# Tail of the cross-attention: five score banks for the last unit, regrouped PV runs, and an earlier token transpose

A Trainium2 kernel in raw Bass, reviewed for correctness before it was run.

## The reference

~~~python
import numpy as np
import jax
import jax.numpy as jnp
def _softmax(x, axis=-1):
    return jax.nn.softmax(x, axis=axis)
def _gelu(x):
    return jax.nn.gelu(x, approximate=True)
def _silu(x):
    return jax.nn.silu(x)
def _sigmoid(x):
    return jax.nn.sigmoid(x)
def _layernorm(x, axis=-1, eps=1e-05):
    m = jnp.mean(x, axis=axis, keepdims=True)
    v = jnp.var(x, axis=axis, keepdims=True)
    return (x - m) / jnp.sqrt(v + eps)
def _scatter_add(tgt, idx, src, axis=0):
    return tgt.at[idx].add(src)
def _segment_sum(src, seg, n):
    return jax.ops.segment_sum(src, seg, n)
kernel_name = 'mk_flamingo_gated_d1_seqx_r8_7691e2'
def setup_inputs(seed: int=0):
    np.random.seed(seed)
    _w = jnp.asarray
    def _rec_inputs():
        import jax
        import jax.numpy as jnp
        _rk = jax.random.key(seed)
        x = -0.0002928 + 1 * jax.random.normal(jax.random.fold_in(_rk, 1), (8, 56, 128), jnp.float32)
        _lenS = 56 - jax.random.randint(jax.random.fold_in(_rk, 7), (8,), 0, max(1, 56 // 4) + 1, jnp.int32)
        _lenS2 = 1500 - jax.random.randint(jax.random.fold_in(_rk, 8), (8,), 0, max(1, 1500 // 4) + 1, jnp.int32)
        _ctx_1024P = jax.random.normal(jax.random.fold_in(_rk, 11), (8, 16, 128), jnp.float32)
        _ctx_1024c = jax.random.dirichlet(jax.random.fold_in(_rk, 511), 0.3 * jnp.ones((16,), jnp.float32), (8, 1500))
        _ctx_1024t = jnp.einsum('bsk,bkd->bsd', _ctx_1024c, _ctx_1024P)
        _ctx_1024t = _ctx_1024t * jax.lax.rsqrt(jnp.mean(jnp.square(_ctx_1024t)) + 1e-12) * 0.953939
        ctx_1024 = 2.81802e-05 + 1.00001 * (_ctx_1024t + 0.3 * jax.random.normal(jax.random.fold_in(_rk, 611), (8, 1500, 128), jnp.float32))
        _g = jax.random.normal(jax.random.fold_in(_rk, 9001), (2, 1), jnp.float32)
        _g = jnp.sign(_g) * jnp.maximum(jnp.abs(_g), 1.0) + (_g == 0) * 1.0
        g_xattn = _g[0]
        g_ffn = _g[1]
        return (x, ctx_1024, g_xattn, g_ffn)
    x, ctx_1024, g_xattn, g_ffn = _rec_inputs()
    def _L0_xattn_setup():
        import jax, jax.numpy as jnp
        import numpy as np
        D_MODEL = 128
        N_HEADS = 16
        HEAD_DIM = D_MODEL // N_HEADS
        key = jax.random.key(seed)
        k1, k2, k3, k4, k5, k6 = jax.random.split(key, 6)
        B, T_q, T_kv = (4, 128, 512)
        s = 1.0 / np.sqrt(D_MODEL)
        return {'query': jax.random.normal(k1, (B, T_q, D_MODEL), dtype=jnp.float32), 'kv_source': jax.random.normal(k2, (B, T_kv, D_MODEL), dtype=jnp.float32), 'w_q': jax.random.normal(k3, (D_MODEL, D_MODEL), dtype=jnp.float32) * s, 'w_k': jax.random.normal(k4, (D_MODEL, D_MODEL), dtype=jnp.float32) * s, 'w_v': jax.random.normal(k5, (D_MODEL, D_MODEL), dtype=jnp.float32) * s, 'w_o': jax.random.normal(k6, (D_MODEL, D_MODEL), dtype=jnp.float32) * s}
    _L0_xattn_all = _L0_xattn_setup()
    _L0_xattn_in = {k: v for k, v in _L0_xattn_all.items() if k in ('w_q', 'w_k', 'w_v', 'w_o')}
    del _L0_xattn_all
    def _L0_ffn_setup():
        import jax, jax.numpy as jnp
        import numpy as np
        H = 128
        F = 512
        E = 8
        TOP_K = 2
        B, S = (1, 256)
        key = jax.random.key(seed)
        k0, k1, k2, k3 = jax.random.split(key, 4)
        hidden_states = jax.random.normal(k0, (B, S, H), dtype=jnp.float32)
        gate_w = jax.random.normal(k1, (E, H), dtype=jnp.float32) * 0.02
        gate_up_w = jax.random.normal(k2, (E, 2 * F, H), dtype=jnp.float32) * 0.02
        down_w = jax.random.normal(k3, (E, H, F), dtype=jnp.float32) * 0.02
        return {'hidden_states': hidden_states, 'gate_w': gate_w, 'gate_up_w': gate_up_w, 'down_w': down_w}
    _L0_ffn_all = _L0_ffn_setup()
    _L0_ffn_in = {k: v for k, v in _L0_ffn_all.items() if k in ('gate_w', 'gate_up_w', 'down_w')}
    del _L0_ffn_all
    return {'x': x, 'ctx_1024': ctx_1024, 'g_xattn': g_xattn, 'g_ffn': g_ffn, 'L0_xattn_w_q': _L0_xattn_in['w_q'], 'L0_xattn_w_k': _L0_xattn_in['w_k'], 'L0_xattn_w_v': _L0_xattn_in['w_v'], 'L0_xattn_w_o': _L0_xattn_in['w_o'], 'L0_ffn_gate_w': _L0_ffn_in['gate_w'], 'L0_ffn_gate_up_w': _L0_ffn_in['gate_up_w'], 'L0_ffn_down_w': _L0_ffn_in['down_w']}
def reference(x, ctx_1024, g_xattn, g_ffn, L0_xattn_w_q, L0_xattn_w_k, L0_xattn_w_v, L0_xattn_w_o, L0_ffn_gate_w, L0_ffn_gate_up_w, L0_ffn_down_w):
    import jax
    import jax.numpy as jnp
    def _L0_xattn_ref(query, kv_source, w_q, w_k, w_v, w_o):
        import jax, jax.numpy as jnp
        import numpy as np
        D_MODEL = 128
        N_HEADS = 16
        HEAD_DIM = D_MODEL // N_HEADS
        B, T_q, _ = query.shape
        T_kv = kv_source.shape[1]
        q = (query @ w_q.T).reshape(B, T_q, N_HEADS, HEAD_DIM)
        k = (kv_source @ w_k.T).reshape(B, T_kv, N_HEADS, HEAD_DIM)
        v = (kv_source @ w_v.T).reshape(B, T_kv, N_HEADS, HEAD_DIM)
        scale = HEAD_DIM ** (-0.5)
        attn = jax.nn.softmax(jnp.einsum('bqhd,bkhd->bhqk', q, k) * scale, axis=-1)
        out = jnp.einsum('bhqk,bkhd->bqhd', attn, v).reshape(B, T_q, D_MODEL)
        return out @ w_o.T
    def _L0_ffn_ref(hidden_states, gate_w, gate_up_w, down_w):
        import jax, jax.numpy as jnp
        import numpy as np
        H = 128
        F = 512
        E = 8
        TOP_K = 2
        B, S = (1, 256)
        b, s, h = hidden_states.shape
        x = hidden_states.reshape(-1, h)
        router_logits = x @ gate_w.T
        probs = jax.nn.softmax(router_logits.astype(jnp.float32), axis=-1)
        topw, sel = jax.lax.top_k(probs, TOP_K)
        topw = topw / jnp.sum(topw, axis=-1, keepdims=True)
        topw = topw.astype(x.dtype)
        combine = jnp.sum(jax.nn.one_hot(sel, E, dtype=x.dtype) * topw[..., None], axis=1)
        gu = jnp.einsum('th,efh->etf', x, gate_up_w)
        gate, up = (gu[..., :F], gu[..., F:])
        hact = up * jax.nn.gelu(gate, approximate=False)
        expert_out = jnp.einsum('etf,ehf->eth', hact, down_w)
        out = jnp.einsum('eth,te->th', expert_out, combine)
        return out.reshape(b, s, h)
    x = x + jnp.tanh(g_xattn[0]) * _L0_xattn_ref(_layernorm(x, axis=-1), ctx_1024, L0_xattn_w_q, L0_xattn_w_k, L0_xattn_w_v, L0_xattn_w_o)
    x = x + jnp.tanh(g_ffn[0]) * _L0_ffn_ref(_layernorm(x, axis=-1), L0_ffn_gate_w, L0_ffn_gate_up_w, L0_ffn_down_w)
    return x
_drawn_inputs = setup_inputs
def setup_inputs(seed=0):
    import zlib
    import numpy as np
    out = dict(_drawn_inputs(seed))
    spreads = {}
    factors = {'L0_ffn_gate_w': 8.0, 'L0_ffn_gate_up_w': 7.562, 'L0_ffn_down_w': 7.538}
    for name, (base, spread) in spreads.items():
        noise = np.random.default_rng([zlib.crc32(name.encode()), seed]).standard_normal(out[name].shape)
        drawn = base * np.exp(spread * noise) if base else spread * noise
        out[name] = jnp.asarray(drawn.astype(out[name].dtype))
    for name, factor in factors.items():
        out[name] = (out[name] * factor).astype(out[name].dtype)
    return out
~~~

## The kernel before

This version passed the check below.

Parts that the change does not touch are left out, as marked.

~~~python
from contextlib import ExitStack
import concourse.bass as bass
from concourse import mybir
B, TQ, D = 8, 56, 128
TK = 1500
H, HD = 16, 8
E, F = 8, 512
EPS = 1e-5
SCALE = HD ** -0.5
TOK = B * TQ
NR = 4
RT = TOK // NR
KT = -(-TK // 128)
LAST = TK - 128 * (KT - 1)
KPAD = 128 * KT
NCH = 3
CK = 512
PARTS = [(0, CK), (CK, TK - CK)]
G, GC = 4, 4 * TQ
NP, PC = 8, 2 * TQ
SC = H * TQ
VP = 17
VW = VP * (NP - 1) + 32
HP = NP // 2
MR = 96
KR = MR + 2 * HP
MOVES = 16 * 3
NU = 2 * B
RUN = 6
RUNS = KT // RUN
LAST_RUN = 4
LAST_RUNS = KT // LAST_RUN
DEN, LATER, ROWS_BANK = 6, 10, 1
PV_ALL = RUNS * (NU - 2) + 2 * LAST_RUNS
FIRST_EXP = 3
FIRST_NORM = 3
UM = NCH * HP
AHEAD = 3
RING = UM + 3
RING0 = UM + AHEAD
TAIL = 10
NB = 3
FT = F // 128
OWN = (NR - 1) * RT
LOGITS_MADE, COMB_MADE = 9, 18
ROWS = 128
# ... lines 47 to 54 left out
def flamingo_block(nc, x, ctxT, g_attn, g_ffn, wqT, wkT, wvT, wo, gwT, guT, dnT, out):
    f32, f32r = mybir.dt.float32, mybir.dt.float32r
    ALU, ACT, AX = mybir.AluOpType, mybir.ActivationFunctionType, mybir.AxisListType
    with ExitStack() as stack:
        def sb(name, shape, dt=f32):
            return stack.enter_context(nc.sbuf_tensor(name, shape, dt))
        def pb(name, shape):
            return stack.enter_context(nc.psum_tensor(name, shape, f32))
        def sem(name):
            return stack.enter_context(nc.semaphore(name))
# ... lines 65 to 117 left out
        GATE, UP, DOWN = range(3)
# ... lines 119 to 131 left out
        q_full = [k_full[64:MR, CK * (g - 1):CK * (g - 1) + TOK] for g in (2, 3)]
        score_ps = pb("score_ps", [128, 3, 512])
        max_ps = pb("max_ps", [128, 3, 512])
        o_ps = pb("o_ps", [128, 512])
        misc_ps = pb("misc_ps", [128, 512])
        q_banks = [max_ps[:, 0, :], max_ps[:, 1, :], o_ps[:, :], misc_ps[:, :]]
        token_banks = [misc_ps[:, D * r:D * r + D] for r in range(NR)]
        xT_ps = max_ps[:, 1, :]
        gate_banks = [score_ps[:, 0, :], score_ps[:, 1, :]]
        up_banks = [score_ps[:, 2, :], misc_ps[:, :], max_ps[:, 2, :]]
        first_banks = [gate_banks + [up_banks[0], o_ps[:, :]], up_banks[1:3] + gate_banks]
        out_banks = gate_banks + up_banks[0:2]
        x_loaded, wo_loaded, ffn_loaded, g_loaded = map(sem, ("x_loaded", "wo_loaded", "ffn_loaded", "g_loaded"))
        wk_loaded, wq_loaded, wv_loaded = map(sem, ("wk_loaded", "wq_loaded", "wv_loaded"))
        ctx_begun = [sem("ctx_begun0"), sem("ctx_begun1")]
        ctx_loaded = [sem("ctx_loaded0"), sem("ctx_loaded1")]
        kx_begun = [sem("kx_begun0"), sem("kx_begun1")]
        kx_loaded = [[sem(f"kx_loaded{u}{g}") for g in range(2)] for u in range(4)]
        consts, mask_ready, cleared, pool_step = map(sem, ("consts", "mask_ready", "cleared", "pool_step"))
        scratch_ready = sem("scratch_ready")
        var_ready, rstd_ready, xn_ready, xT_done, xT_saved = map(sem, ("var_ready", "rstd_ready", "xn_ready", "xT_done", "xT_saved"))
        q_done, q_high_saved, q_low_saved, q_full_saved, q_rest_saved = map(
            sem, ("q_done", "q_high_saved", "q_low_saved", "q_full_saved", "q_rest_saved"))
        k_done, k_saved, k_low_saved = map(sem, ("k_done", "k_saved", "k_low_saved"))
        v_done, v_saved = map(sem, ("v_done", "v_saved"))
# ... lines 157 to 177 left out
        def batch(i, par):
            return 2 * i + par
        def unit(i, par, h):
            return 4 * i + 2 * par + h
        def ring(u, k):
            return RING0 + RING * u + k
        def ahead(i, par, h, k):
# ... lines 185 to 255 left out
        def _(pool):
# ... lines 257 to 324 left out
            serial(nc.gpsimd.memset(combT[:, :].bitcast(f32), 0.0))
            def normalise(i, par, h, turn=RING + DEN):
                u = unit(i, par, h)
                half = "p (s c) -> p s c"
                pool.wait_ge(max_taken, ring(u, turn) + 1)
                nc.gpsimd.tensor_tensor(o_norm[:, i, 2 * h:2 * h + 2, par, :],
                                        o_sb[:, PC * h:PC * h + PC].rearrange(half, s=2),
                                        inv_den[:, PC * h:PC * h + PC].rearrange(half, s=2), ALU.mult
                                        ).then_inc(o_norm_ready, 1)
            def body(i, par):
                b = batch(i, par)
                pool.wait_ge(scores_done, KT * 2 * b + 1)
                stage(b + 1, 1 - par, 1)
                k_rest(b + 2, par, 0)
                pool.wait_ge(scores_done, KT * (2 * b + 1))
                stage(b + 2, par, 0)
                k_rest(b + 2, par, 1)
# ... lines 342 to 344 left out
            with pool.Fori(0, B // 2 - 1) as i:
                body(i, 0)
                body(i, 1)
            pool.wait_ge(scores_done, KT * (NU - 4) + 1)
            stage(B - 1, 1, 1)
            normalise(3, 0, 0)
            def weights_rest(kind, e, par, made):
                pool.wait_ge(weights_high, made)
                nc.gpsimd.tensor_tensor(weight_parts[:, kind, par, 1, :], weights_of(kind, e),
                                        weight_parts[:, kind, par, 0, :].bitcast(f32), ALU.subtract
                                        ).then_inc(weights_low, 1)
            def split_weights(kind, e, made):
                nc.gpsimd.tensor_copy(weight_parts[:, kind, e, 0, :], weights_of(kind, e)).then_inc(weights_high, 1)
                weights_rest(kind, e, e, made)
            def select(e, par):
                nc.gpsimd.tensor_copy(expert_now[:, par, :], bc(row_mask[:, e].unsqueeze(1), [ROWS, 128])).then_inc(select_ready, 1)
            pool.wait_ge(ffn_loaded, 16 * (1 + 2 * E))
            pool.wait_ge(scores_done, KT * (NU - 2))
            split_weights(GATE, 0, 1)
            normalise(3, 0, 1, RING + LAST_RUN)
            pool.wait_ge(nm_step, 3 * NU)
            split_weights(GATE, 1, 2)
            pool.wait_ge(var_ready, 2)
            nc.gpsimd.tensor_tensor(rstd[:, 0:NR - 1], var_eps[:, 0:NR - 1], minus_half[:, 0:NR - 1], ALU.pow
                                    ).then_inc(rstd_ready, 1)
            pool.wait_ge(xn_ready, 2 * NR - 1)
            split_weights(UP, 0, 3)
            split_weights(DOWN, 0, 4)
            normalise(3, 1, 0, TAIL)
            pool.wait_ge(var_ready, 3)
            nc.gpsimd.tensor_tensor(rstd[:, NR - 1:NR], var_eps[:, NR - 1:NR], minus_half[:, NR - 1:NR], ALU.pow
                                    ).then_inc(rstd_ready, 1)
# ... lines 377 to 398 left out
        def _(act):
            act.dma_start(wk_sb[:, :], wkT).then_inc(wk_loaded, 16)
            act.dma_start(wq_sb[:, :, :], wqT).then_inc(wq_loaded, 16)
            act.dma_start(wv_sb[:, :], wvT).then_inc(wv_loaded, 16)
            act.wait_ge(scratch_ready, 1)
            nc.scalar.activation(scratch[:, :], scratch[:, :], ACT.Exp).then_inc(exp_done, FIRST_EXP)
            def k_copy(b, par, n, bank, whole=True):
                start, size = chunk(n)
                act.wait_ge(k_done, NCH * b + n + 1)
                nc.scalar.activation(k_high[:, par, start:start + size], bank[:, 0:size], ACT.Copy
                                     ).then_inc(k_saved, 1 if whole else 2)
                if whole:
                    nc.scalar.activation(k_full[:, start:start + size], bank[:, 0:size], ACT.Copy).then_inc(k_saved, 1)
            def keys_moved(i, par):
                for h in range(2):
                    for g in range(2):
                        act.wait_ge(kx_loaded[2 * par + h][g], MOVES * (i + 1))
            def v_copy(b, par, n):
                act.wait_ge(v_done, 3 * b + n + 1)
                dst = v_sb[:, par, 4 * n:4 * n + 4, 0:VP * NP].rearrange("k t (p c) -> k t p c", p=NP)[:, :, :, 0:16]
                src = misc_ps[:, :].rearrange("k (t p c) -> k t p c", t=4, p=NP)
                nc.scalar.activation(dst, src, ACT.Copy).then_inc(v_saved, 1)
            def exp_tile(i, par, h, t):
                act.wait_ge(scores_done, KT * unit(i, par, h) + t + 1)
                nc.scalar.activation(probs[:, (KT * h + t) % 8, :], score_ps[:, t % 3, 0:SC // 2],
                                     ACT.Exp, scale=SCALE).then_inc(exp_done, 1)
            def o_copy(i, par, h, attended=None):
                u = unit(i, par, h)
                act.wait_ge(o_norm_ready, u + FIRST_NORM - 1)
                act.wait_ge(pv_done, RUNS * (u + 1) if attended is None else attended)
                nc.scalar.activation(o_sb[:, PC * h:PC * h + PC], o_ps[:, PC * h:PC * h + PC], ACT.Copy
                                     ).then_inc(o_saved, 1)
            def q_copy(g):
                act.wait_ge(q_done, g + 1)
                nc.scalar.activation(q_parts[:, g, :], q_banks[g][0:MR, 0:TOK], ACT.Copy).then_inc(q_high_saved, 1)
            k_copy(0, 0, 0, score_ps[:, 0, :], whole=False)
            act.wait_ge(xT_done, 1)
            nc.scalar.activation(xnT[:, :], misc_ps[:, 0:TOK], ACT.Copy).then_inc(xT_saved, 1)
            k_copy(0, 0, 1, score_ps[:, 1, :], whole=False)
            q_copy(0)
# ... lines 439 to 442 left out
            for g in (2, 3):
                nc.scalar.activation(q_full[g - 2], q_banks[g][64:MR, 0:TOK], ACT.Copy).then_inc(q_full_saved, 1)
            act.wait_ge(cleared, 2)
            for n in range(NCH):
                v_copy(0, 0, n)
            act.wait_ge(g_loaded, 32)
            nc.scalar.activation(tanh_g[:, :], gates[:, :], ACT.Tanh).then_inc(tanh_ready, 1)
            act.wait_ge(q_rest_saved, 2)
            for n in range(NCH):
                k_copy(1, 1, n, score_ps[:, n, :])
            v_copy(1, 1, 0)
            def evacuate(i, par, h, c):
# ... lines 455 to 457 left out
                elif h == 1 and c == 2:
                    act.wait_ge(pv_done, RUNS * (2 * b + 1) + 1)
                    v_copy(b + 2, par, 0)
                else:
                    if h == 0 and c == 0:
                        keys_moved(i, par)
                        act.wait_ge(k_low_saved, NCH * (b + 2))
                    k_copy(b + 2, par, 2 if h else c // 2, misc_ps)
            def attention(i, par, h, jobs=(evacuate, evacuate, evacuate)):
# ... lines 467 to 476 left out
                o_copy(i, par, h)
            def last_values(i, par, h, c):
                v_copy(B - 1, 1, 1 + c)
            with act.Fori(0, B // 2 - 1) as i:
                attention(i, 0, 0)
                attention(i, 0, 1)
                attention(i, 1, 0)
                attention(i, 1, 1)
            attention(3, 0, 0, jobs=(last_values, last_values, None))
            attention(3, 0, 1, jobs=(None, None, None))
            for t in range(KT):
                exp_tile(3, 1, 0, t)
            for t in range(KT):
                exp_tile(3, 1, 1, t)
                if t == 2:
                    o_copy(3, 1, 0, PV_ALL - LAST_RUNS)
            o_copy(3, 1, 1, PV_ALL)
            act.wait_ge(xT_done, 2)
            nc.scalar.activation(xnT[:, 0:OWN], xT_ps[:, 0:OWN], ACT.Copy).then_inc(xT_saved, 1)
            nc.scalar.activation(x_high[:, 0:OWN], xT_ps[:, 0:OWN], ACT.Copy).then_inc(xT_saved, 1)
            def weights_copy(kind, e, par):
                nc.scalar.activation(weight_parts[:, kind, par, 0, :], weights_of(kind, e), ACT.Copy).then_inc(weights_high, 1)
            def gelu(e, par, j, banks=gate_banks):
                act.wait_ge(gate_done, FT * e + j + 1)
                nc.scalar.activation(gelu_sb[:, par, j, :], banks[j % len(banks)][:, 0:TOK], ACT.Gelu).then_inc(gelu_ready, 1)
            act.wait_ge(ffn_loaded, 16 * (1 + 2 * E))
            act.wait_ge(xT_done, 3)
            nc.scalar.activation(xnT[:, OWN:TOK], xT_ps[:, OWN:TOK], ACT.Copy).then_inc(xT_saved, 1)
            nc.scalar.activation(x_high[:, OWN:TOK], xT_ps[:, OWN:TOK], ACT.Copy).then_inc(xT_saved, 1)
            act.wait_ge(router_step, LOGITS_MADE)
            nc.scalar.activation(pr[:, :, :], logits[:, :, :], ACT.Exp).then_inc(logits_exp, 1)
            nc.scalar.activation(scratch[:, :], tanh_g[:, 0:1], ACT.Gelu)
            act.wait_ge(pv_done, PV_ALL)
            for e in range(2):
                for j in range(FT):
                    gelu(e, e, j, first_banks[e])
            weights_copy(GATE, 2, 0)
            act.wait_ge(combT_done, 1)
            nc.scalar.activation(combT[0:2 * E, :], max_ps[0:2 * E, 1, 0:TOK], ACT.Copy).then_inc(combT_saved, 1)
            def expert(i, par, split_down=True, split_gate=True):
                e = batch(i, par)
                def hact_copy(j):
                    act.wait_ge(hact_full, FT * e + j + 1)
                    nc.scalar.activation(hact_parts[:, j, 0, :], hact[:, j, :], ACT.Copy).then_inc(hact_high, 1)
                if split_down:
                    act.wait_ge(up_done, FT * e + 1)
                    weights_copy(DOWN, e + 1, 1 - par)
                hact_copy(0)
# ... lines 525 to 540 left out
            expert(2, 1, split_down=False, split_gate=False)
            act.wait_ge(down_done, E * FT)
            nc.scalar.activation(yT, o_ps[:, 0:TOK], ACT.Copy).then_inc(y_saved, 1)
        @block.vector
        def _(dve):
            ln = [0]
            def layer_norm(src, turn, first, end, between=None):
                for r in range(first, end):
                    nc.vector.bn_stats(stats[:, r, :], src[:, r, :]).then_inc(ln_step, 1)
# ... lines 550 to 560 left out
                for r in range(first, end):
                    nc.vector.tensor_scalar(xn[:, r, :], src[:, r, :], mean_var[:, r, 0:1], rstd[:, r:r + 1],
                                            ALU.subtract, ALU.mult).then_inc(xn_ready, 1)
            def attended(turn, first, end, between=None):
                for r in range(first, end):
                    dve.wait_ge(wo_done, r + 1)
# ... lines 567 to 570 left out
            def k_rest(b, n, bank):
                start, size = chunk(n)
                dve.wait_ge(k_saved, 2 * (NCH * b + n + 1))
                nc.vector.tensor_tensor(k_low[:, 0, start:start + size], bank[:, 0:size],
                                        k_high[:, 0, start:start + size].bitcast(f32), ALU.subtract
                                        ).then_inc(k_low_saved, 1)
            def take_max(turn, bank, n, first=False, turns=1):
                p, c = max_product(n, first)
                size = chunk(c)[1]
                dve.wait_ge(max_done, turn + 1)
                nc.vector.reduce_max(part_max[:, p, c:c + 1], max_ps[0:PC, bank, 0:size],
                                     AX.X).then_inc(max_taken, turns)
            def negate_max(v, taken):
                dve.wait_ge(max_taken, taken)
                nc.vector.tensor_reduce(neg_max[:, :], part_max[:, :, :], AX.X, ALU.max, negate=True).then_inc(nm_step, 1)
                dve.wait_ge(nm_step, 3 * v + 1)
# ... lines 587 to 590 left out
                dve.wait_ge(nm_step, 3 * v + 3)
            def max_rows(v, bank, par, h):
                dve.wait_ge(rows_done, v + 1)
                dst = qx[MR:KR, par, 2 * h:2 * h + 2, :].rearrange("r g (p c) -> r (g p) c", p=2)
                full = [2 * HP, HP, PC]
                nc.vector.tensor_tensor(dst, bc(max_ps[0:2 * HP, bank, 0:PC].unsqueeze(1), full),
                                        bc(pair_mask[:, :].unsqueeze(2), full), ALU.mult).then_inc(rows_made, 1)
            def invert(u, h, turn, bank):
                dve.wait_ge(o_norm_ready, u + FIRST_NORM - 1)
                dve.wait_ge(max_done, turn + 1)
                nc.vector.reciprocal(inv_den[:, PC * h:PC * h + PC], max_ps[:, bank, 0:PC]).then_inc(max_taken, 1)
            nc.vector.memset(blank, 0.0).then_inc(blank_ready, 1)
            nc.vector.memset(scratch[:, :], 0.0).then_inc(scratch_ready, 1)
            nc.vector.memset(ctx_sb[:, 0, TK:KPAD], 0.0).then_inc(o_norm_ready, 1)
            nc.vector.memset(ctx_sb[:, 1, TK:KPAD], 0.0).then_inc(o_norm_ready, FIRST_NORM - 1)
            nc.vector.memset(o_sb[:, PC:2 * PC], 1.0).then_inc(o_saved, 1)
            values = v_sb[:, :, :, 0:VP * NP].rearrange("k a t (p c) -> k (a t) p c", p=NP)
            nc.vector.memset(values[:, :, :, VP - 1:VP], 1.0).then_inc(cleared, 1)
# ... lines 609 to 635 left out
            def attention(i, par, h):
                u = unit(i, par, h)
                for n in range(RUN):
                    take_max(ring(u, n), n % 3, AHEAD + n)
                invert(u - 1, 1 - h, ring(u, DEN), DEN % 3)
                for n in range(RUN + AHEAD, UM):
                    take_max(ring(u, n - 2), (n - 2) % 3, n)
                negate_max(u + 1, ring(u, LATER))
                for n in range(AHEAD):
                    take_max(ring(u, LATER + n), (LATER + n) % 3, n, turns=3 if n == AHEAD - 1 else 1)
                max_rows(u + 1, ROWS_BANK, *ahead(i, par, h, 1)[1:])
            def last_but_one(u):
                for n in range(LAST_RUN):
                    take_max(ring(u, n), n % 3, AHEAD + n)
                invert(u - 1, 1, ring(u, LAST_RUN), LAST_RUN % 3)
                for n in range(LAST_RUN + 1, TAIL):
                    take_max(ring(u, n), n % 3, AHEAD + n - 1)
                negate_max(u + 1, ring(u, TAIL))
                max_rows(u + 1, ROWS_BANK, 1, 1)
            with dve.Fori(0, B // 2 - 1) as i:
                attention(i, 0, 0)
                attention(i, 0, 1)
                attention(i, 1, 0)
                attention(i, 1, 1)
            attention(3, 0, 0)
            attention(3, 0, 1)
            last_but_one(NU - 2)
            dve.wait_ge(tanh_ready, 1)
            attended(2, 0, NR - 1)
            nc.vector.memset(zeros.bitcast(f32), 0.0).then_inc(zeros_ready, 1)
            invert(NU - 2, 0, ring(NU - 2, TAIL), (TAIL + 1) % 3)
            invert(NU - 1, 1, ring(NU - 2, TAIL + 1), (TAIL + 2) % 3)
            dve.wait_ge(max_taken, ring(NU - 2, TAIL + 1) + 1)
            nc.vector.tensor_tensor(o_norm[:, NR - 1, 2:4, 1, :], o_sb[:, PC:2 * PC].rearrange("p (s c) -> p s c", s=2),
                                    inv_den[:, PC:2 * PC].rearrange("p (s c) -> p s c", s=2), ALU.mult
                                    ).then_inc(o_norm_ready, 1)
            def x_rest(first, end, saved):
                dve.wait_ge(xT_saved, saved)
                nc.vector.tensor_tensor(x_low[:, first:end], xnT[:, first:end], x_high[:, first:end].bitcast(f32),
                                        ALU.subtract).then_inc(x_split, 1)
            x_rest(0, OWN, 3)
            steps = [0]
            def serial(ins):
                steps[0] += 1
                ins.then_inc(router_step, 1)
                dve.wait_ge(router_step, steps[0])
            raw = max_ps[0:RT, 2, 0:NR * E].rearrange("t (r e) -> t r e", r=NR)
            big = [RT, NR, E]
            def less_max(first, end):
                dve.wait_ge(logits_done, end)
                serial(nc.vector.reduce_max(row8[:, 0, first:end], raw[:, first:end, :], AX.X))
                serial(nc.vector.tensor_tensor(logits[:, first:end, :], raw[:, first:end, :],
                                               bc(row8[:, 0, first:end].unsqueeze(2), [RT, end - first, E]), ALU.subtract))
            def compare(first, end):
# ... lines 690 to 714 left out
            def x_expert_full(e, par):
                dve.wait_ge(bc_done, e + 1)
                nc.vector.tensor_tensor(x_expert, max_ps[:, par, 0:TOK], xnT[:, :], ALU.mult).then_inc(xe_full, 1)
            def x_expert_copy(e, par):
                dve.wait_ge(xe_full, e + 1)
# ... lines 720 to 727 left out
            def expert(i, par):
                e = batch(i, par)
                def product(j):
# ... lines 731 to 733 left out
                    nc.vector.tensor_tensor(hact[:, j, :], up_banks[j % NB][:, 0:TOK], gelu_sb[:, par, j, :],
                                            ALU.mult).then_inc(hact_full, 1)
                def rest(j):
                    dve.wait_ge(hact_high, FT * e + j + 1)
# ... lines 738 to 753 left out
            def late_product(e, j):
                dve.wait_ge(up_done, FT * e + j + 1)
                nc.vector.tensor_tensor(hact_late[e % 2][:, j, :], up_banks[j % NB][:, 0:TOK], gelu_sb[:, e % 2, j, :],
                                        ALU.mult).then_inc(hact_full, 1)
            dve.wait_ge(gelu_ready, FT * (E - 1))
            late_product(E - 2, 0)
# ... lines 760 to 768 left out
            for r in range(NR):
                dve.wait_ge(yT_done, r + 1)
                nc.vector.scalar_tensor_tensor(out_sb[:, r, :], out_banks[r][0:RT, 0:D], tanh_g[0:RT, 1:2],
                                               x1[:, r, :], ALU.mult, ALU.add).then_inc(out_ready, 1)
        @block.tensor
        def _(pe):
            def k_project(b, par, n, bank):
                start, size = chunk(n)
                nc.tensor.matmul(bank[:, 0:size], wk_sb[:, :], ctx_sb[:, par, start:start + size],
                                 start=True, stop=True).then_inc(k_done, 1)
            def v_project(par, n):
                for k in range(4):
                    t = 4 * n + k
                    last = nc.tensor.matmul(misc_ps[:, 128 * k:128 * k + 128], ctx_sb[:, par, 128 * t:128 * t + 128],
                                            wv_sb[:, :], start=True, stop=True)
                last.then_inc(v_done, 1)
            def begin(i, par, h):
                pe.wait_ge(rows_made, unit(i, par, h) + 1)
                if par == 0 and h == 1:
                    pe.wait_ge(kx_ones, 4)
            def scores(i, par, h, t):
                pe.wait_ge(exp_done, KT * unit(i, par, h) + t + FIRST_EXP - 2)
                m = 128 if t < KT - 1 else LAST
                for g in range(2):
                    last = nc.tensor.matmul(score_ps[0:m, t % 3, GC * g:GC * g + GC],
                                            kx[0:KR, 2 * par + h, g, 128 * t:128 * t + m],
                                            qx[0:KR, par, 2 * h + g, :], start=True, stop=True)
                last.then_inc(scores_done, 1)
            def next_bank(turn):
                pe.wait_ge(max_taken, turn - 2)
            def max_scores(i, par, h, n, turn, bank, first=False, turns=1):
                v, slot = unit(i, par, h), 2 * par + h
                p, c = max_product(n, first)
                start, size = chunk(c)
                if n == 0:
                    pe.wait_ge(qx_ready, v + 1)
                if not first and n % 6 == 0:
                    pe.wait_ge(kx_loaded[slot][n // 6], MOVES * (i + 1))
                if not first or n >= 3:
                    next_bank(turn)
                nc.tensor.matmul(max_ps[0:PC, bank, 0:size], qx[0:MR, par, 2 * h + p // 2, PC * (p % 2):PC * (p % 2) + PC],
                                 kx[0:MR, slot, p // 2, start:start + size], start=True, stop=True
                                 ).then_inc(max_done, turns)
            def attend(i, par, h, q, run=RUN):
                u = unit(i, par, h)
                if q == 0 and h == 0:
                    pe.wait_ge(v_saved, NCH * (batch(i, par) + 1))
                pe.wait_ge(exp_done, KT * u + run * (q + 1) + FIRST_EXP)
                for t in range(run * q, run * q + run):
                    m = 128 if t < KT - 1 else LAST
                    for j in range(HP):
                        p = HP * h + j
                        last = nc.tensor.matmul(o_ps[32 * j:32 * j + 32, PC * h:PC * h + PC],
                                                v_sb[0:m, par, t, VP * p:VP * p + 32],
                                                probs[0:m, (KT * h + t) % 8, PC * j:PC * j + PC],
                                                start=(t == 0), stop=(t == KT - 1), skip_group_check=True)
                last.then_inc(pv_done, 1)
            def transpose_max(v, turn, bank):
                pe.wait_ge(nm_step, 3 * (v + 1))
                next_bank(turn)
                nc.tensor.matmul(max_ps[0:2 * HP, bank, 0:PC],
                                 neg_max_parts[:, :, :].bitcast(f32).rearrange("t a p -> t (a p)"),
                                 ident[0:PC, 0:PC], start=True, stop=True).then_inc(rows_done, 1)
            def denominators(u, h, turn, bank):
                pe.wait_ge(o_saved, u + 2)
                next_bank(turn)
# ... lines 835 to 865 left out
            for r in range(NR):
                pe.wait_ge(xn_ready, r + 1)
                last = nc.tensor.matmul(misc_ps[:, RT * r:RT * r + RT], xn[:, r, :], ident[0:RT, 0:RT],
                                        start=True, stop=True)
            last.then_inc(xT_done, 1)
            pe.wait_ge(ctx_begun[1], 16)
            k_project(0, 0, 1, score_ps[:, 1, :])
            pe.wait_ge(wq_loaded, 16)
            pe.wait_ge(xT_saved, 1)
            def q_project(g):
                nc.tensor.matmul(q_banks[g][0:MR, 0:TOK], wq_sb[:, g, :], xnT[:, :], start=True, stop=True
# ... lines 877 to 933 left out
                max_scores(*u2, AHEAD - 1, ring(u, LATER + AHEAD - 1), (LATER + AHEAD - 1) % 3, turns=3)
                job(i, par, h, 2)
                transpose_max(u + 1, ring(u, LATER + AHEAD), ROWS_BANK)
                attend(i, par, h, 1)
            def project_out(r, normalised):
                pe.wait_ge(o_norm_ready, normalised)
                for n in range(4):
                    last = nc.tensor.matmul(token_banks[r][0:RT, :], o_norm[:, r, n, :, :].rearrange("p b c -> p (b c)"),
                                            wo_sb[:, n, :], start=(n == 0), stop=(n == 3))
                last.then_inc(wo_done, 1)
            def project_row(i, par, h, c):
                project_out(c, FIRST_NORM + 4 * (c + 1))
            def transpose_tokens(first, end, ready):
                for r in range(first, end):
                    pe.wait_ge(xn_ready, ready + r + 1)
                    last = nc.tensor.matmul(xT_ps[:, RT * r:RT * r + RT], xn[:, r, :], ident[0:RT, 0:RT],
                                            start=True, stop=True)
                last.then_inc(xT_done, 1)
            with pe.Fori(0, B // 2 - 1) as i:
                for par in range(2):
                    for h in range(2):
                        attention(i, par, h)
            attention(3, 0, 0, last_values)
            pe.wait_ge(v_saved, NCH * B)
            pe.wait_ge(wo_loaded, 16)
            attention(3, 0, 1, project_row)
            def last_scores(h, first, end):
                for t in range(first, end):
                    if t == 0:
                        begin(3, 1, h)
                    scores(3, 1, h, t)
            def last_max(n, turn):
                max_scores(3, 1, 1, n, ring(NU - 2, turn), turn % 3)
            def keep_warm(times, bank=o_ps):
                for _ in range(times):
                    nc.tensor.matmul(bank[:, 0:128], den_sel[:, :], den_sel[:, :], start=True, stop=True)
            for t in range(LAST_RUN):
                last_max(AHEAD + t, t)
                last_scores(0, t, t + 1)
            denominators(NU - 3, 1, ring(NU - 2, LAST_RUN), LAST_RUN % 3)
            for t in range(4, 7):
                last_max(AHEAD + t, t + 1)
                last_scores(0, t, t + 1)
            attend(3, 1, 0, 0, LAST_RUN)
            for t in range(7, 9):
                last_max(AHEAD + t, t + 1)
                last_scores(0, t, t + 1)
            last_scores(0, 9, 11)
            attend(3, 1, 0, 1, LAST_RUN)
            transpose_max(NU - 1, ring(NU - 2, TAIL), ROWS_BANK)
            last_scores(0, 11, KT)
            last_scores(1, 0, 3)
            attend(3, 1, 0, 2, LAST_RUN)
            last_scores(1, 3, 6)
            denominators(NU - 2, 0, ring(NU - 2, TAIL), (TAIL + 1) % 3)
            last_scores(1, 6, 7)
            attend(3, 1, 1, 0, LAST_RUN)
            last_scores(1, 7, 11)
            attend(3, 1, 1, 1, LAST_RUN)
            transpose_tokens(0, NR - 1, NR)
            last_scores(1, 11, KT)
            attend(3, 1, 1, 2, LAST_RUN)
            denominators(NU - 1, 1, ring(NU - 2, TAIL + 1), (TAIL + 2) % 3)
            def route(first, end):
                for r in range(first, end):
                    nc.tensor.matmul(max_ps[0:RT, 2, E * r:E * r + E], xnT[:, RT * r:RT * r + RT], gw_sb[:, :],
                                     start=True, stop=True).then_inc(logits_done, 1)
            keep_warm(2)
            pe.wait_ge(xT_saved, 2)
            pe.wait_ge(ffn_loaded, 16 * (1 + 2 * E))
            pe.wait_ge(max_taken, ring(NU - 2, TAIL) + 1)
            route(0, NR - 1)
            def product3(out, w_high, w_low, high, low, start=True, stop=True):
                nc.tensor.matmul(out, w_high, high, start=start, stop=False, skip_group_check=True)
                nc.tensor.matmul(out, w_high, low, start=False, stop=False, skip_group_check=True)
                return nc.tensor.matmul(out, w_low, high, start=False, stop=stop, skip_group_check=True)
            def parts(kind, par, j):
                return [weight_parts[:, kind, par, s, 128 * j:128 * j + 128] for s in range(2)]
            def gate(par, j, banks=gate_banks):
                product3(banks[j % len(banks)][:, 0:TOK], *parts(GATE, par, j), x_high, x_low).then_inc(gate_done, 1)
            def gate_part(par, j, first, end):
                return product3(first_banks[par][j][:, first:end], *parts(GATE, par, j), x_high[:, first:end], x_low[:, first:end])
# ... lines 1016 to 1020 left out
            def spread_first():
                pe.wait_ge(router_step, COMB_MADE)
                for r in range(NR):
                    last = nc.tensor.matmul(max_ps[:, 0, RT * r:RT * r + RT], bc(comb[:, r, 0:1], [RT, 128]),
                                            ident[0:RT, 0:RT], start=True, stop=True)
                last.then_inc(bc_done, 1)
            project_out(NR - 1, FIRST_NORM + NU)
            pe.wait_ge(x_split, 1)
# ... lines 1029 to 1034 left out
            keep_warm(2, max_ps[:, 0, :])
            pe.wait_ge(xT_saved, 4)
            route(NR - 1, NR)
            pe.wait_ge(x_split, 2)
            for j in range(FT):
                gate_part(0, j, OWN, TOK).then_inc(gate_done, 1)
            gate_part(1, 0, OWN, TOK).then_inc(gate_done, 1)
            pe.wait_ge(router_step, LOGITS_MADE)
            gate(1, 1, first_banks[1])
# ... lines 1044 to 1049 left out
            for r in range(NR):
                last = nc.tensor.matmul(max_ps[0:16, 1, RT * r:RT * r + RT],
                                        comb_parts[:, r, :, :].bitcast(f32).rearrange("t a e -> t (a e)"),
                                        ident[0:RT, 0:RT], start=True, stop=True)
            last.then_inc(combT_done, 1)
            pe.wait_ge(gelu_ready, FT + 2)
            pe.wait_ge(zeros_ready, 1)
# ... lines 1057 to 1106 left out
def kernel(x, ctx_1024, g_xattn, g_ffn, L0_xattn_w_q, L0_xattn_w_k, L0_xattn_w_v, L0_xattn_w_o,
# ... lines 1108 to 1120 left out
    arrays = {
# ... lines 1122 to 1125 left out
        "wqT": layout(np.tile(np.asarray(L0_xattn_w_q).T.reshape(D, G, 1, 32), (1, 1, 3, 1)).reshape(D, G, MR)),
# ... lines 1127 to 1135 left out
    args = [nc.dram_tensor(f"in_{n}", a.shape, f32, kind="ExternalInput").ap() for n, a in arrays.items()]
    result = nc.dram_tensor("out_0", (RT, NR, D), f32, kind="ExternalOutput").ap()
# ... lines 1138 to 1141 left out
~~~

## The change

The last attention unit now rotates its score tiles through five PSUM banks, the three of `score_ps` plus two `max_ps` banks that are idle by then, so the tensor engine can run further ahead of the exponentials. Unit 14 returns to the regular six-tile PV runs. Unit 15 uses uneven runs from `LAST_RUNS` and waits tile by tile. The second layer norm's first three rows are transposed into a score bank before the last PV runs. The scalar engine can then copy them, and the vector engine split them, while PV and the last denominators are still under way.

~~~diff
--- before.py
+++ after.py
@@ -27,12 +27,11 @@
 MOVES = 16 * 3
 NU = 2 * B
 RUN = 6
 RUNS = KT // RUN
-LAST_RUN = 4
-LAST_RUNS = KT // LAST_RUN
 DEN, LATER, ROWS_BANK = 6, 10, 1
-PV_ALL = RUNS * (NU - 2) + 2 * LAST_RUNS
+LAST_RUNS = [(0, 4), (4, 9), (9, KT)]
+PV_ALL = RUNS * (NU - 1) + len(LAST_RUNS)
 FIRST_EXP = 3
 FIRST_NORM = 3
 UM = NCH * HP
 AHEAD = 3
@@ -140,8 +139,10 @@
         gate_banks = [score_ps[:, 0, :], score_ps[:, 1, :]]
         up_banks = [score_ps[:, 2, :], misc_ps[:, :], max_ps[:, 2, :]]
         first_banks = [gate_banks + [up_banks[0], o_ps[:, :]], up_banks[1:3] + gate_banks]
         out_banks = gate_banks + up_banks[0:2]
+        last_banks = [score_ps[:, 0, :], score_ps[:, 1, :], score_ps[:, 2, :], max_ps[:, 1, :], max_ps[:, 2, :]]
+        early_xT_ps = score_ps[:, 2, :]
         x_loaded, wo_loaded, ffn_loaded, g_loaded = map(sem, ("x_loaded", "wo_loaded", "ffn_loaded", "g_loaded"))
         wk_loaded, wq_loaded, wv_loaded = map(sem, ("wk_loaded", "wq_loaded", "wv_loaded"))
         ctx_begun = [sem("ctx_begun0"), sem("ctx_begun1")]
         ctx_loaded = [sem("ctx_loaded0"), sem("ctx_loaded1")]
@@ -360,9 +361,9 @@
                 nc.gpsimd.tensor_copy(expert_now[:, par, :], bc(row_mask[:, e].unsqueeze(1), [ROWS, 128])).then_inc(select_ready, 1)
             pool.wait_ge(ffn_loaded, 16 * (1 + 2 * E))
             pool.wait_ge(scores_done, KT * (NU - 2))
             split_weights(GATE, 0, 1)
-            normalise(3, 0, 1, RING + LAST_RUN)
+            normalise(3, 0, 1)
             pool.wait_ge(nm_step, 3 * NU)
             split_weights(GATE, 1, 2)
             pool.wait_ge(var_ready, 2)
             nc.gpsimd.tensor_tensor(rstd[:, 0:NR - 1], var_eps[:, 0:NR - 1], minus_half[:, 0:NR - 1], ALU.pow
@@ -417,11 +418,12 @@
                 act.wait_ge(v_done, 3 * b + n + 1)
                 dst = v_sb[:, par, 4 * n:4 * n + 4, 0:VP * NP].rearrange("k t (p c) -> k t p c", p=NP)[:, :, :, 0:16]
                 src = misc_ps[:, :].rearrange("k (t p c) -> k t p c", t=4, p=NP)
                 nc.scalar.activation(dst, src, ACT.Copy).then_inc(v_saved, 1)
-            def exp_tile(i, par, h, t):
+            def exp_tile(i, par, h, t, banks=None):
+                bank = banks[t % len(banks)] if banks else score_ps[:, t % 3, :]
                 act.wait_ge(scores_done, KT * unit(i, par, h) + t + 1)
-                nc.scalar.activation(probs[:, (KT * h + t) % 8, :], score_ps[:, t % 3, 0:SC // 2],
+                nc.scalar.activation(probs[:, (KT * h + t) % 8, :], bank[:, 0:SC // 2],
                                      ACT.Exp, scale=SCALE).then_inc(exp_done, 1)
             def o_copy(i, par, h, attended=None):
                 u = unit(i, par, h)
                 act.wait_ge(o_norm_ready, u + FIRST_NORM - 1)
@@ -485,16 +487,15 @@
             attention(3, 0, 0, jobs=(last_values, last_values, None))
             attention(3, 0, 1, jobs=(None, None, None))
             for t in range(KT):
                 exp_tile(3, 1, 0, t)
+            o_copy(3, 1, 0)
             for t in range(KT):
-                exp_tile(3, 1, 1, t)
-                if t == 2:
-                    o_copy(3, 1, 0, PV_ALL - LAST_RUNS)
+                exp_tile(3, 1, 1, t, last_banks)
+            act.wait_ge(xT_done, 2)
+            nc.scalar.activation(xnT[:, 0:OWN], early_xT_ps[:, 0:OWN], ACT.Copy).then_inc(xT_saved, 1)
+            nc.scalar.activation(x_high[:, 0:OWN], early_xT_ps[:, 0:OWN], ACT.Copy).then_inc(xT_saved, 1)
             o_copy(3, 1, 1, PV_ALL)
-            act.wait_ge(xT_done, 2)
-            nc.scalar.activation(xnT[:, 0:OWN], xT_ps[:, 0:OWN], ACT.Copy).then_inc(xT_saved, 1)
-            nc.scalar.activation(x_high[:, 0:OWN], xT_ps[:, 0:OWN], ACT.Copy).then_inc(xT_saved, 1)
             def weights_copy(kind, e, par):
                 nc.scalar.activation(weight_parts[:, kind, par, 0, :], weights_of(kind, e), ACT.Copy).then_inc(weights_high, 1)
             def gelu(e, par, j, banks=gate_banks):
                 act.wait_ge(gate_done, FT * e + j + 1)
@@ -644,12 +645,12 @@
                 for n in range(AHEAD):
                     take_max(ring(u, LATER + n), (LATER + n) % 3, n, turns=3 if n == AHEAD - 1 else 1)
                 max_rows(u + 1, ROWS_BANK, *ahead(i, par, h, 1)[1:])
             def last_but_one(u):
-                for n in range(LAST_RUN):
+                for n in range(DEN):
                     take_max(ring(u, n), n % 3, AHEAD + n)
-                invert(u - 1, 1, ring(u, LAST_RUN), LAST_RUN % 3)
-                for n in range(LAST_RUN + 1, TAIL):
+                invert(u - 1, 1, ring(u, DEN), DEN % 3)
+                for n in range(DEN + 1, TAIL):
                     take_max(ring(u, n), n % 3, AHEAD + n - 1)
                 negate_max(u + 1, ring(u, TAIL))
                 max_rows(u + 1, ROWS_BANK, 1, 1)
             with dve.Fori(0, B // 2 - 1) as i:
@@ -660,21 +661,20 @@
             attention(3, 0, 0)
             attention(3, 0, 1)
             last_but_one(NU - 2)
             dve.wait_ge(tanh_ready, 1)
-            attended(2, 0, NR - 1)
+            attended(2, 0, NR - 1, lambda: invert(NU - 2, 0, ring(NU - 2, TAIL), 0))
             nc.vector.memset(zeros.bitcast(f32), 0.0).then_inc(zeros_ready, 1)
-            invert(NU - 2, 0, ring(NU - 2, TAIL), (TAIL + 1) % 3)
-            invert(NU - 1, 1, ring(NU - 2, TAIL + 1), (TAIL + 2) % 3)
-            dve.wait_ge(max_taken, ring(NU - 2, TAIL + 1) + 1)
-            nc.vector.tensor_tensor(o_norm[:, NR - 1, 2:4, 1, :], o_sb[:, PC:2 * PC].rearrange("p (s c) -> p s c", s=2),
-                                    inv_den[:, PC:2 * PC].rearrange("p (s c) -> p s c", s=2), ALU.mult
-                                    ).then_inc(o_norm_ready, 1)
             def x_rest(first, end, saved):
                 dve.wait_ge(xT_saved, saved)
                 nc.vector.tensor_tensor(x_low[:, first:end], xnT[:, first:end], x_high[:, first:end].bitcast(f32),
                                         ALU.subtract).then_inc(x_split, 1)
             x_rest(0, OWN, 3)
+            invert(NU - 1, 1, ring(NU - 2, TAIL + 1), 1)
+            dve.wait_ge(max_taken, ring(NU - 2, TAIL + 1) + 1)
+            nc.vector.tensor_tensor(o_norm[:, NR - 1, 2:4, 1, :], o_sb[:, PC:2 * PC].rearrange("p (s c) -> p s c", s=2),
+                                    inv_den[:, PC:2 * PC].rearrange("p (s c) -> p s c", s=2), ALU.mult
+                                    ).then_inc(o_norm_ready, 1)
             steps = [0]
             def serial(ins):
                 steps[0] += 1
                 ins.then_inc(router_step, 1)
@@ -785,13 +785,17 @@
             def begin(i, par, h):
                 pe.wait_ge(rows_made, unit(i, par, h) + 1)
                 if par == 0 and h == 1:
                     pe.wait_ge(kx_ones, 4)
-            def scores(i, par, h, t):
-                pe.wait_ge(exp_done, KT * unit(i, par, h) + t + FIRST_EXP - 2)
+            def scores(i, par, h, t, banks=None):
                 m = 128 if t < KT - 1 else LAST
+                bank = banks[t % len(banks)] if banks else score_ps[:, t % 3, :]
+                if banks is None or t < 3:
+                    pe.wait_ge(exp_done, KT * unit(i, par, h) + t + FIRST_EXP - 2)
+                elif t >= len(banks):
+                    pe.wait_ge(exp_done, KT * unit(i, par, h) + t + FIRST_EXP - len(banks) + 1)
                 for g in range(2):
-                    last = nc.tensor.matmul(score_ps[0:m, t % 3, GC * g:GC * g + GC],
+                    last = nc.tensor.matmul(bank[0:m, GC * g:GC * g + GC],
                                             kx[0:KR, 2 * par + h, g, 128 * t:128 * t + m],
                                             qx[0:KR, par, 2 * h + g, :], start=True, stop=True)
                 last.then_inc(scores_done, 1)
             def next_bank(turn):
@@ -808,14 +812,18 @@
                     next_bank(turn)
                 nc.tensor.matmul(max_ps[0:PC, bank, 0:size], qx[0:MR, par, 2 * h + p // 2, PC * (p % 2):PC * (p % 2) + PC],
                                  kx[0:MR, slot, p // 2, start:start + size], start=True, stop=True
                                  ).then_inc(max_done, turns)
-            def attend(i, par, h, q, run=RUN):
+            def attend(i, par, h, q, runs=None):
                 u = unit(i, par, h)
+                first, end = runs[q] if runs else (RUN * q, RUN * q + RUN)
                 if q == 0 and h == 0:
                     pe.wait_ge(v_saved, NCH * (batch(i, par) + 1))
-                pe.wait_ge(exp_done, KT * u + run * (q + 1) + FIRST_EXP)
-                for t in range(run * q, run * q + run):
+                if not runs:
+                    pe.wait_ge(exp_done, KT * u + end + FIRST_EXP)
+                for t in range(first, end):
+                    if runs:
+                        pe.wait_ge(exp_done, KT * u + t + 1 + FIRST_EXP)
                     m = 128 if t < KT - 1 else LAST
                     for j in range(HP):
                         p = HP * h + j
                         last = nc.tensor.matmul(o_ps[32 * j:32 * j + 32, PC * h:PC * h + PC],
@@ -942,12 +950,12 @@
                                             wo_sb[:, n, :], start=(n == 0), stop=(n == 3))
                 last.then_inc(wo_done, 1)
             def project_row(i, par, h, c):
                 project_out(c, FIRST_NORM + 4 * (c + 1))
-            def transpose_tokens(first, end, ready):
+            def transpose_tokens(first, end, ready, bank=xT_ps):
                 for r in range(first, end):
                     pe.wait_ge(xn_ready, ready + r + 1)
-                    last = nc.tensor.matmul(xT_ps[:, RT * r:RT * r + RT], xn[:, r, :], ident[0:RT, 0:RT],
+                    last = nc.tensor.matmul(bank[:, RT * r:RT * r + RT], xn[:, r, :], ident[0:RT, 0:RT],
                                             start=True, stop=True)
                 last.then_inc(xT_done, 1)
             with pe.Fori(0, B // 2 - 1) as i:
                 for par in range(2):
@@ -960,41 +968,36 @@
             def last_scores(h, first, end):
                 for t in range(first, end):
                     if t == 0:
                         begin(3, 1, h)
-                    scores(3, 1, h, t)
+                    scores(3, 1, h, t, last_banks if h else None)
             def last_max(n, turn):
                 max_scores(3, 1, 1, n, ring(NU - 2, turn), turn % 3)
             def keep_warm(times, bank=o_ps):
                 for _ in range(times):
                     nc.tensor.matmul(bank[:, 0:128], den_sel[:, :], den_sel[:, :], start=True, stop=True)
-            for t in range(LAST_RUN):
+            for t in range(RUN):
                 last_max(AHEAD + t, t)
                 last_scores(0, t, t + 1)
-            denominators(NU - 3, 1, ring(NU - 2, LAST_RUN), LAST_RUN % 3)
-            for t in range(4, 7):
+            denominators(NU - 3, 1, ring(NU - 2, RUN), RUN % 3)
+            for t in range(RUN, 8):
                 last_max(AHEAD + t, t + 1)
                 last_scores(0, t, t + 1)
-            attend(3, 1, 0, 0, LAST_RUN)
-            for t in range(7, 9):
-                last_max(AHEAD + t, t + 1)
-                last_scores(0, t, t + 1)
-            last_scores(0, 9, 11)
-            attend(3, 1, 0, 1, LAST_RUN)
+            last_max(UM - 1, TAIL - 1)
+            attend(3, 1, 0, 0)
+            last_scores(0, 8, 11)
             transpose_max(NU - 1, ring(NU - 2, TAIL), ROWS_BANK)
             last_scores(0, 11, KT)
-            last_scores(1, 0, 3)
-            attend(3, 1, 0, 2, LAST_RUN)
-            last_scores(1, 3, 6)
-            denominators(NU - 2, 0, ring(NU - 2, TAIL), (TAIL + 1) % 3)
-            last_scores(1, 6, 7)
-            attend(3, 1, 1, 0, LAST_RUN)
-            last_scores(1, 7, 11)
-            attend(3, 1, 1, 1, LAST_RUN)
-            transpose_tokens(0, NR - 1, NR)
-            last_scores(1, 11, KT)
-            attend(3, 1, 1, 2, LAST_RUN)
-            denominators(NU - 1, 1, ring(NU - 2, TAIL + 1), (TAIL + 2) % 3)
+            attend(3, 1, 0, 1)
+            last_scores(1, 0, 5)
+            denominators(NU - 2, 0, ring(NU - 2, TAIL), 0)
+            last_scores(1, 5, 8)
+            attend(3, 1, 1, 0, LAST_RUNS)
+            last_scores(1, 8, KT)
+            transpose_tokens(0, NR - 1, NR, early_xT_ps)
+            attend(3, 1, 1, 1, LAST_RUNS)
+            attend(3, 1, 1, 2, LAST_RUNS)
+            denominators(NU - 1, 1, ring(NU - 2, TAIL + 1), 1)
             def route(first, end):
                 for r in range(first, end):
                     nc.tensor.matmul(max_ps[0:RT, 2, E * r:E * r + E], xnT[:, RT * r:RT * r + RT], gw_sb[:, :],
                                      start=True, stop=True).then_inc(logits_done, 1)
~~~

## The check

The check is the build for the chip, then a run in the instruction-level simulator with its race detector on. The run must end, and the outputs must be finite and agree with the reference within bounds. The ways it can end:

A. it passes
B. a data race: two accesses to the same memory (SBUF, PSUM or DRAM) that nothing orders, a PSUM bank conflict among them
C. a semaphore race: a wait that different increments can meet, or an increment or clear that is not ordered with a wait and can change what the wait sees
D. deadlock or hang: instructions wait on each other for ever, whether the build finds the cycle, the simulator stops, or the run times out
E. NaN or inf turns up in an output or on the way
F. wrong values: finite, but they differ from the reference by more than the check allows
G. a read of memory that was never written or still holds another tile's data, or an access out of bounds
H. the build refuses the kernel: no space, an operand or instruction that the hardware rules do not allow, or a check of the builder such as low-precision accumulation
I. the chip stops the program with an error

## The review, before the run

Constants: KT=12, NU=16, RING=15. `exp_done` starts at 3, so the exp of unit 15 tile k brings it to 184+k.

**Score banks, unit 15.**
- Tiles 0–2 wait for 181+t, which is unit 14's tile 9+t in the same bank. Safe.
- Tile 3 goes to `max_ps` bank 1. Its last reader is `max_rows(15)`, and `begin` waits `rows_made` 16. Safe.
- Tile 4 goes to `max_ps` bank 2. Turn 8 was taken before `nm_step` 48, which `transpose_max` waits for. Safe.
- Tiles 5–11 wait for 180+t+3-5+1 = 179+t, which is exp of tile t-5. Safe.

**Early transpose: least trust.** `early_xT_ps` is `score_ps[:, 2, :]`, which is `last_banks[2]`. Unit 15 uses that bank for tiles 2 and 7.
- The transposes must therefore follow exp of tile 7, which is `exp_done` ≥ 191.
- PE order is `last_scores(1, 8, KT)`, then `transpose_tokens(0, NR - 1, NR, early_xT_ps)`. The largest `exp_done` wait before it is in scores t=11: 180+11+3-5+1 = 190, which covers only tile 6.
- The per-tile waits for tiles 4–8 are in `attend(3, 1, 1, 1, LAST_RUNS)`, which now comes after the transposes.
- `transpose_tokens` itself waits only on `xn_ready` 5..7. That chain runs through `wo_done`, Pool's `rstd_ready`, and at most `invert(NU - 2, ...)`, which follows `denominators(NU - 2, 0, ...)`. PE issues those denominators before scores of tile 5. Nothing in the chain follows exp of tile 7.

So ACT's read of `bank[:, 0:SC // 2]` (columns 0–447) and PE's write of columns 0–335 in the same bank are unordered.

The overlap is also likely in time. `xn_ready` should be met several exps earlier. PE is released for scores t=11 when exp 6 ends, which is when ACT starts exp 7. Two score matmuls later PE writes bank 2. This is a data race and also a same-bank PE/ACT access, which the Trainium skill's PSUM page calls a collision. One more wait, `exp_done` ≥ 191, would close it.

**probs ring (8 slots).** Unit 14 tiles 8–11 reuse tiles 0–3, after `attend(3,1,0,0)`. Unit 15 tiles 0–7 reuse unit 14 tiles 4–11, after both of its attends. Tiles 8–11 reuse unit 15 tiles 0–3, after run (0,4). Safe.

**Max ring, unit 14.** PE turns 0–5, denominators at 6 (bank 0), then 7, 8, 9. DVE takes 0–5, inverts at `DEN`, takes 7–9 with matching n. `normalise(3, 0, 1)` waits ring(14,6)+1. Safe.

**Last denominators.** Bank 0 was freed by turn 9. Bank 1 was freed by exp 8, which the later attends wait for. `route` uses bank 2 after exp 9. Safe.

**pv_done.** 2·15+3 = 33 = `PV_ALL`; `o_copy(3,1,0)` waits 30. Match.

**o_saved, o_norm_ready.** The denominators need 16 and 17, supplied by o_copy of units 14 and 15. The final count is 3+16 = 19, as `project_out` asks. Match.

**xT_saved.** 1, then 2 and 3 before `x_rest(0, OWN, 3)`. Match.

**Deadlock.** `invert(NU - 2)` inside `attended` needs only PE work before the transposes. ACT's copies need the transposes, which do not need ACT's `o_copy(3,1,1)`. No cycle found.

**Later reuse of score bank 2.** `first_banks[0][2]` comes after `x_split` 1, hence after both ACT copies. Safe.

**Uninitialised reads.** Tile 11 writes 92 rows of `score_ps` bank 1. The remaining rows hold tile 6, and PV reads only 0:m. Safe.

**Not visible.** The storage behind `x_high` and `x_low` is left out. They are now written without a wait for the last PV runs, so an alias with `probs` or `v_sb` would be another race.

Chances: A 8%, B 84%, C 2%, D 2%, E 1%, F 2%, G 0.5%, H 0.5%, I 0%.

Forecast: B.

## The result

The version failed with a data race.

~~~text
PsumBankConflict: PSUM bank conflict (core 0): PE WRITE(score_ps) and the earlier Activation READ(score_ps) both use PSUM bank 2, partitions 0-31, and nothing orders them: the earlier instruction is Activation instruction #284 and engine PE is only synchronized with Activation instructions through #283. Two engines may not access one 2048-byte PSUM bank within the same 32-partition quadrant at the same time, reads included and whether or not their bytes overlap (here partitions 0-127 on Activation and 0-127 on PE): the bank is one single-ported RAM per partition and the hardware does not arbitrate. On trn2 the NEFF runs to completion and NRT reports TRAINIUM_NC_ERROR_TYPE_PSUM_COLLISION (NRT_EXEC_COMPLETED_WITH_ERR, code 1004), a colliding read can return corrupted data and a colliding Activation or DVE write is mostly dropped; measured for every pairing of a PE write, an Activation read or write and a DVE read or write in one block, clean across quadrants and across banks. Order the two with a semaphore wait, or put them on different banks. (neuron-cc's scheduler fences such pairs, in a pass concourse does not run; Tile serializes the accesses to each PSUM bank.)
Prior Instruction I-1123 : ACT Activation wait:S[scores_done]>=188 out=[dt.float32@probs_set+1344:[[3584, 128], [1, 448]]] in=[dt.float32@score_ps_set+1024:[[1536, 128], [1, 448]], 0, 0.3535533905932738, 0] func=ActivationFunctionType.Exp  update:S[exp_done]++1
Current Instruction I-3425 :  PE Matmult wait:S[xn_ready]>=5 out=[dt.float32@score_ps_set+1024:[[1536, 128], [1, 112]]] in=[dt.float32@ident_set:[[128, 112], [1, 112]], dt.float32@xn_set:[[512, 112], [1, 128]]] start_tensor_calc=True stop_tensor_calc=True tile_size=(128, 128) tile_position=(0, 0) 
~~~

## The repair

A later version passed the same check. Against the failing version:

~~~diff
--- before.py
+++ after.py
@@ -987,18 +987,19 @@
             last_scores(0, 8, 11)
             transpose_max(NU - 1, ring(NU - 2, TAIL), ROWS_BANK)
             last_scores(0, 11, KT)
             attend(3, 1, 0, 1)
             last_scores(1, 0, 5)
             denominators(NU - 2, 0, ring(NU - 2, TAIL), 0)
             last_scores(1, 5, 8)
             attend(3, 1, 1, 0, LAST_RUNS)
             last_scores(1, 8, KT)
+            pe.wait_ge(exp_done, KT * (NU - 1) + 8 + FIRST_EXP)
             transpose_tokens(0, NR - 1, NR, early_xT_ps)
             attend(3, 1, 1, 1, LAST_RUNS)
             attend(3, 1, 1, 2, LAST_RUNS)
             denominators(NU - 1, 1, ring(NU - 2, TAIL + 1), 1)
             def route(first, end):
                 for r in range(first, end):
                     nc.tensor.matmul(max_ps[0:RT, 2, E * r:E * r + E], xnT[:, RT * r:RT * r + RT], gw_sb[:, :],
                                      start=True, stop=True).then_inc(logits_done, 1)
             keep_warm(2)
~~~

## Why

**The fault.** The change makes `score_ps` bank 2 serve two purposes in the tail. `last_banks` has five entries, and entry 2 is `score_ps[:, 2, :]`, so unit 15's tiles 2 and 7 use it. `early_xT_ps = score_ps[:, 2, :]` then makes the same bank the target of the token transposes. The PE order is:

- `last_scores(1, 8, KT)`
- `transpose_tokens(0, NR - 1, NR, early_xT_ps)`
- `attend(3, 1, 1, 1, LAST_RUNS)`

**The arithmetic.** `exp_done` starts at `FIRST_EXP` = 3, and each exponential adds 1. The exponential of unit 15's tile k therefore raises it to 3 + 180 + k + 1 = 184 + k. Tile 7 is finished at 191.

- Before the transposes, `attend(3, 1, 1, 0, LAST_RUNS)` waits for at most 187, at tile 3.
- Score tiles 5 to 11 wait for `KT * unit(i, par, h) + t + FIRST_EXP - len(banks) + 1`, which is 179 + t; tiles 0 to 2 wait for at most 183, and tiles 3 and 4 do not wait on `exp_done`. The largest is 190 at t = 11, so tile 6 is covered and tile 7 is not.
- `transpose_tokens` itself waits only on `xn_ready`.
- The waits that reach tile 7 are in the per-tile loop of `attend(3, 1, 1, 1, LAST_RUNS)`, after the transposes.

**The tool message fits.** The earlier instruction waits for `scores_done` >= 188 = 180 + 7 + 1, which is tile 7. It reads `score_ps_set+1024`, which is bank 2 at 512 elements per bank. It writes `probs_set+1344`, which is slot 3 at 448 per slot, and (12 + 7) % 8 = 3. The PE instruction waits for `xn_ready` >= 5 = NR + 0 + 1, so it is the transpose of row 0, 112 columns wide. PE is synchronized only through Activation #283, one short of #284. That matches a bound of 190 where 191 was needed.

**How the edge was lost.** In the version before, `attend(3, 1, 1, 1, LAST_RUN)` stood before the transposes and waited for 180 + 8 + 3 = 191. The transposes wrote `max_ps` bank 1, which held no score tile then. The change moved the transposes ahead of that run and put them in a bank the exponentials still read.

**The repair.** The only line added is `pe.wait_ge(exp_done, KT * (NU - 1) + 8 + FIRST_EXP)`, again 191. It stands in PE order directly before the transposes, so all of them follow the exponential of tile 7, the last score tile in bank 2. ScalarE then reads the bank only after `xT_done` reaches 2. This is a real ordering and cures the hazard. It makes no cycle, because PE has by then issued all of unit 15's score tiles and the PV runs that `o_copy(3, 1, 0)` waits for, and the passing run ended. The repaired version passes with this one line added.

**Not involved.** The repair leaves untouched the five-bank rotation among the score tiles, the uneven PV runs, the new `PV_ALL`, the return to six-tile runs for unit 14, the moved inversions and the new place of `o_copy(3, 1, 0)`. The passing run gives no sign that any of them is wrong.

**Not settled.** The report says that nothing orders the two accesses. It does not show whether they overlapped in simulated time or whether a value was damaged. Placing the transposes after `attend(3, 1, 1, 1, LAST_RUNS)` would also order them, since its last wait is 192. That is not run.

## On a chip

Yes, if the two accesses coincide: the Trainium skill's PSUM page measures a TensorE write racing a ScalarE read in one bank and quadrant as a collision error (status 1004), and says colliding reads mostly get wrong data. By the code, a transpose that lands first also replaces tile 7's scores in its 112 columns (columns 0–335 for all three), so the exponential would act on token values there. How often the timing would allow this on a chip is not shown.

## The review in hindsight

The review forecast the right letter and named the pair that the tool reports. The deciding step was to find the largest `exp_done` wait that PE passes before the transposes and convert it into a tile: "180+11+3-5+1 = 190, which covers only tile 6". It set this against 191 for tile 7. Following the `xn_ready` chain and finding that "Nothing in the chain follows exp of tile 7" closed the other way in which an order could have existed. The wait it proposed, `exp_done` ≥ 191, is the one the repair adds.

One statement goes further than the evidence: "The overlap is also likely in time." The review supports it by the order in which the engines are released, and by an expectation about `xn_ready`; it computed no engine times. The tool objects to the missing order, which needs no such estimate.

## What to carry to other kernels

When a PSUM bank joins a longer rotation and is also given a second job, find the last tile that uses it. Then compute the semaphore value at which that tile's reader is done, and compare it with the largest wait the new writer's engine has already passed. A rotation of n banks whose waits cover no more than each bank's previous reader leaves the last n tiles unconfirmed by those waits; here five banks and twelve tiles left tiles 7 to 11 open. When work is moved ahead of another step, check which waits of that step it had been relying on.
